# A change to a kernel

A Trainium2 kernel in Tile for eight cores. Each change is traced through the code before it is run; then its result is given, and at the end why.

## The inputs

From the reference program:

~~~python
kernel_name = 'mk_decoder_preln_d1_seqx_r4_1612eb'
~~~

The reference program's inputs, by name, type and shape, before any split over the cores:

~~~text
x: bfloat16 [16, 256, 512]
ctx_2048: bfloat16 [16, 256, 512]
L0_attn_Wq: bfloat16 [512, 512]
L0_attn_bq: bfloat16 [512]
L0_attn_Wk: bfloat16 [512, 512]
L0_attn_bk: bfloat16 [512]
L0_attn_Wv: bfloat16 [512, 512]
L0_attn_bv: bfloat16 [512]
L0_attn_Wo: bfloat16 [512, 512]
L0_attn_bo: bfloat16 [512]
L0_attn_slopes: bfloat16 [16]
L0_xattn_ssm_kernel: bfloat16 [32, 512]
L0_xattn_D: bfloat16 [32]
L0_ffn_router_gate: bfloat16 [8, 512]
L0_ffn_expert_gate_up: bfloat16 [8, 512, 512]
L0_ffn_expert_down: bfloat16 [8, 256, 512]
~~~

## The kernel

This version passes the check below.

~~~python
import numpy as np
import ml_dtypes
import concourse.bass as bass
from concourse import mybir
from concourse.replica_groups import get_cc_xor_peer_info
BF = mybir.dt.bfloat16
F32 = mybir.dt.float32
ALU = mybir.AluOpType
ACT = mybir.ActivationFunctionType
GROUPS = [list(range(8))]
EPS = 1e-5
def input_shard_spec():
    c = ("core_a", "core_b", "hbm")
    return {"x": (c, None, None), "ctx_2048": (c, None, None)}
def view(ap, off, dims):
    return bass.AP(ap.tensor, ap.offset + off, [list(ap.ap[0])] + [list(d) for d in dims])
def kernel(tc, ins, outs):
    nc = tc.nc
    out = outs[0]
    X = ins["x"][:, :, :].rearrange("b (h p) e -> p (b h) e", p=128)
    C = ins["ctx_2048"][:, :, :].rearrange("b (h p) e -> p (b h) e", p=128)
    j = np.arange(128)[:, None]
    x3 = np.arange(384)[None, :]
    const_np = np.concatenate([np.eye(128), -np.abs(j - x3 + 128)], axis=1).astype(ml_dtypes.bfloat16)
    const_d = nc.inline_tensor(const_np, name="const_ia")
    sel_np = np.zeros((8, 8, 128), np.float32)
    for e in range(8):
        sel_np[e, e, :] = 1.0
    sel_d = nc.inline_tensor(sel_np.reshape(8, 1024).astype(ml_dtypes.bfloat16), name="const_sel")
    kpad_d = nc.dram_tensor("kpad", [32, 640], BF)
    with tc.sbuf_pool(name="one", bufs=1) as one, \
         tc.sbuf_pool(name="s4", bufs=10) as s4, \
         tc.sbuf_pool(name="rot", bufs=2) as rot, \
         tc.sbuf_pool(name="small", bufs=1) as small, \
         tc.tile_pool(name="dr", bufs=1, space=bass.MemoryType.DRAM) as dr, \
         tc.psum_pool(name="psc", bufs=3) as psc, \
         tc.psum_pool(name="ptp", bufs=2) as ptp, \
         tc.psum_pool(name="pac", bufs=3) as pac:
        def t4(name):
            return s4.tile([128, 2112], BF, name=name, tag="s4k")
        def sc(name):
            return psc.tile([128, 512], F32, name=name, tag="sc")
        def acc(name):
            return pac.tile([128, 512], F32, name=name, tag="acc")
        def tp(name, dt=BF):
            return ptp.tile([128, 512], dt, name=name, tag="tp")
        xt = one.tile([128, 4, 512], BF, name="xt")
        nc.sync.dma_start(out=xt[:, 0:2, :], in_=X[:, 0:2, :])
        cst = one.tile([128, 512], BF, name="cst")
        nc.scalar.dma_start(out=cst[:], in_=const_d[:, :])
        kp = small.tile([32, 640], BF, name="kp")
        slp = small.tile([128, 16], BF, name="slp")
        nc.scalar.dma_start(out=slp[:], in_=ins["L0_attn_slopes"][:].partition_broadcast(128))
        nc.gpsimd.memset(kp[:, 0:128], 0.0)
        brow = small.tile([8, 128], BF, name="brow")
        nc.gpsimd.dma_start(out=brow[0:4, :], in_=ins["L0_attn_bq"][:].rearrange("(c p) -> c p", p=128))
        nc.gpsimd.dma_start(out=brow[4:8, :], in_=ins["L0_attn_bk"][:].rearrange("(c p) -> c p", p=128))
        ident = cst[:, 0:128]
        A = cst[:, 128:512]
        wn = {}
        def load_w(nm, eng):
            t = t4("wn" + nm)
            eng.dma_start(out=t[:, 0:2048].rearrange("p (c e) -> p c e", c=4),
                          in_=ins["L0_attn_W" + nm][:, :].rearrange("(c p) e -> p c e", p=128))
            wn[nm] = t[:, 0:2048].rearrange("p (c e) -> p c e", c=4)
        load_w("q", nc.scalar)
        load_w("k", nc.sync)
        load_w("v", nc.sync)
        bv = small.tile([128, 512], BF, name="bv")
        nc.scalar.dma_start(out=bv[:], in_=ins["L0_attn_bv"][:].partition_broadcast(128))
        nc.sync.dma_start(out=xt[:, 2:4, :], in_=X[:, 2:4, :])
        dcol = small.tile([32, 1], BF, name="dcol")
        nc.scalar.dma_start(out=kp[:, 128:640], in_=ins["L0_xattn_ssm_kernel"][:, :])
        nc.scalar.dma_start(out=dcol[:], in_=ins["L0_xattn_D"][:].rearrange("(p o) -> p o", o=1))
        ct = rot.tile([128, 4, 512], BF, name="ct", tag="ct", bufs=1)
        nc.sync.dma_start(out=ct[:], in_=C)
        rg = small.tile([8, 512], BF, name="rg")
        nc.scalar.dma_start(out=rg[:], in_=ins["L0_ffn_router_gate"][:, :])
        bo = small.tile([128, 512], BF, name="bo")
        nc.scalar.dma_start(out=bo[:], in_=ins["L0_attn_bo"][:].partition_broadcast(128))
        sel = small.tile([8, 8, 128], BF, name="sel")
        nc.scalar.dma_start(out=sel[:], in_=sel_d[:, :].rearrange("k (e m) -> k e m", e=8))
        mhalf = small.tile([128, 1], F32, name="mhalf")
        nc.vector.memset(mhalf[:], -0.5)
        slf = small.tile([128, 16], F32, name="slf")
        BI = one.tile([128, 16, 384], F32, name="BI")
        def ln_front(src, uid):
            st = rot.tile([128, 6], F32, name="st" + uid, tag="st", bufs=4)
            mv = rot.tile([128, 2], F32, name="mv" + uid, tag="mv", bufs=4)
            rs = rot.tile([128, 1], F32, name="rs" + uid, tag="rs", bufs=4)
            nc.vector.bn_stats(out=st[:], in_=src)
            nc.vector.bn_aggr(out=mv[:], in_=st[:])
            nc.vector.tensor_scalar_add(out=mv[:, 1:2], in0=mv[:, 1:2], scalar1=EPS)
            nc.gpsimd.tensor_tensor(out=rs[:], in0=mv[:, 1:2], in1=mhalf[:], op=ALU.pow)
            return mv, rs
        def ln_back(src, dst, stats):
            mv, rs = stats
            return nc.vector.tensor_scalar(out=dst, in0=src, scalar1=mv[:, 0:1], scalar2=rs[:],
                                           op0=ALU.subtract, op1=ALU.mult)
        def layernorm(src, dst, uid):
            return ln_back(src, dst, ln_front(src, uid))
        cnt = [0]
        def copy(dst, src):
            cnt[0] += 1
            if cnt[0] % 2:
                nc.vector.tensor_copy(out=dst, in_=src)
            else:
                nc.scalar.copy(out=dst, in_=src)
        def transpose4(srcs, name, pool=None):
            ps = tp(name) if pool is None else pool.tile([128, 512], BF, name=name, tag="acc")
            for k in range(4):
                nc.tensor.transpose(out=ps[:, k * 128:(k + 1) * 128], in_=srcs[k], identity=ident)
            return ps
        xT = t4("xT")[:, 0:2048].rearrange("p (c t) -> p c t", c=4)
        xb = one.tile([128, 4, 512], F32, name="xb")
        def ln1(b):
            ts = range(2 * b, 2 * b + 2)
            stats = [ln_front(xt[:, t, :], f"a{t}") for t in ts]
            for t in ts:
                xh = rot.tile([128, 512], BF, name="xh", tag="ln", bufs=3)
                ln_back(xt[:, t, :], xh[:], stats[t - 2 * b])
                ps = transpose4([xh[:, k * 128:(k + 1) * 128] for k in range(4)], "trx")
                copy(xT[:, :, t * 128:(t + 1) * 128], ps[:].rearrange("p (c t) -> p c t", c=4))
        wT = {}
        def make_wT(nm, fb):
            if fb == 0:
                wT[nm] = t4("wT" + nm)[:, 0:2048].rearrange("p (c t) -> p c t", c=4)
            ps = transpose4([wn[nm][:, fb, eb * 128:(eb + 1) * 128] for eb in range(4)], "trw", pac if nm in "kv" else None)
            copy(wT[nm][:, :, fb * 128:(fb + 1) * 128], ps[:].rearrange("p (c t) -> p c t", c=4))
        SC = 32.0 ** -0.5
        QT = t4("QT")[:, 0:2048].rearrange("p (c t) -> p c t", c=4)
        KT = t4("KT")[:, 0:2048].rearrange("p (c t) -> p c t", c=4)
        V = t4("V")[:, 0:2112].rearrange("p (t h d) -> p t h d", t=4, h=16)
        bcol = small.tile([128, 8], F32, name="bcol")
        rT = small.tile([128, 4, 8], BF, name="rT")
        def qk(b, fb):
            if b == 0:
                make_wT("q", fb)
                make_wT("k", fb)
            ps = sc("psqk")
            for k, nm in enumerate("qk"):
                for eb in range(4):
                    nc.tensor.matmul(ps[:, k * 256:(k + 1) * 256], lhsT=wT[nm][:, eb, fb * 128:(fb + 1) * 128],
                                     rhs=xT[:, eb, b * 256:(b + 1) * 256], start=(eb == 0), stop=(eb == 3))
            nc.vector.tensor_scalar(out=QT[:, fb, b * 256:(b + 1) * 256], in0=ps[:, 0:256], scalar1=bcol[:, fb:fb + 1],
                                    scalar2=SC, op0=ALU.add, op1=ALU.mult)
            nc.scalar.activation(out=KT[:, fb, b * 256:(b + 1) * 256], in_=ps[:, 256:512], func=ACT.Identity,
                                 bias=bcol[:, 4 + fb:5 + fb])
        def vproj(b):
            for t in range(2 * b, 2 * b + 2):
                ps = acc("psv")
                for eb in range(4):
                    nc.tensor.matmul(ps[:], lhsT=xT[:, eb, t * 128:(t + 1) * 128], rhs=wT["v"][:, eb, :],
                                     start=(eb == 0), stop=(eb == 3))
                nc.vector.tensor_add(out=V[:, t, :, 0:32], in0=ps[:].rearrange("p (h d) -> p h d", h=16),
                                     in1=bv[:].rearrange("p (h d) -> p h d", h=16))
        def bias_strip(h):
            if h % 2:
                nc.scalar.activation(out=BI[:, h, :], in_=A, func=ACT.Identity, scale=slf[:, h:h + 1])
            else:
                nc.vector.tensor_scalar(out=BI[:, h, :], in0=A, scalar1=slf[:, h:h + 1], scalar2=None, op0=ALU.mult)
        def to_ext(dst, ps, b, half):
            src = ps[:].rearrange("p (l h i) -> p l h i", l=4, h=16)
            d = dst[:, half * 16:(half + 1) * 16, :, b, :].rearrange("p h l i -> p l h i")
            copy(d[:, :, :, 0:8], src)
            nc.gpsimd.tensor_copy(out=d[:, :, :, 8:12], in_=d[:, :, :, 0:4])
        cx = one.tile([128, 32, 4, 2, 12], BF, name="cx")
        Y = one.tile([128, 32, 4, 2, 36], BF, name="Y")
        NCH = 8
        HC = 32 // NCH
        Ts = {}
        def load_T(b, ch):
            Ts[b, ch] = rot.tile([128, HC, 512], BF, name="T", tag="T", bufs=2)
            nc.sync.dma_start(out=Ts[b, ch][:], in_=bass.AP(kpad_d[:, :].tensor, ch * HC * 640 + 1,
                                                            [[1, 128], [640, HC], [1, 512]]))
        def context_steps(b):
            for t in range(2 * b, 2 * b + 2):
                cr = rot.tile([128, 512], BF, name="cr", tag="cr", bufs=2)
                nc.gpsimd.tensor_copy(out=cr[:], in_=view(ct[:, t, :], 511, [[-1, 512]]))
                ps = transpose4([cr[:, (3 - k) * 128:(4 - k) * 128] for k in range(4)], "trc")
                to_ext(cx, ps, t // 2, t % 2)
                yield 0.4
        def conv_steps(b, ch):
            T = Ts[b, ch]
            for hp in range(HC // 2):
                ps = acc("psy")
                h0 = ch * HC + 2 * hp
                for hh in range(2):
                    h = h0 + hh
                    kv = rot.tile([128, 4, 5, 8], BF, name="kv", tag="kv", bufs=4)
                    eng = nc.vector if h % 4 == 0 else nc.gpsimd
                    c = cx[:, h, :, b]
                    eng.tensor_mul(out=kv[:], in0=view(c, 0, [[24, 4], [0, 5], [1, 8]]),
                                   in1=view(c, 0, [[24, 4], [1, 5], [1, 8]]))
                    kvh = kv[:].rearrange("p m d i -> p m (d i)")
                    for d in range(4):
                        nc.tensor.matmul(ps[:, hh * 144 + d * 36:hh * 144 + 144],
                                         lhsT=T[:, 2 * hp + hh, d * 128:(d + 1) * 128],
                                         rhs=kvh[:, 0:4 - d, 0:36], start=(d == 0), stop=(d == 3))
                nc.scalar.copy(out=Y[:, h0:h0 + 2, :, b, :],
                               in_=ps[:, 0:288].rearrange("p (h l c) -> p h l c", h=2, l=4))
                yield 0.45
        Wgu = one.tile([128, 8, 4, 512], BF, name="Wgu")
        Wd = one.tile([128, 8, 2, 512], BF, name="Wd")
        def load_ffn():
            for e in range(8):
                nc.sync.dma_start(out=Wgu[:, e], in_=ins["L0_ffn_expert_gate_up"][e].rearrange("(c p) n -> p c n", p=128))
                nc.sync.dma_start(out=Wd[:, e], in_=ins["L0_ffn_expert_down"][e].rearrange("(c p) n -> p c n", p=128))
        qx = one.tile([128, 32, 4, 2, 12], BF, name="qx")
        w8 = small.tile([128, 4, 8], BF, name="w8")
        o = xt
        gat = dr.tile([4, 8, 128, 512], BF, name="gat")
        late = {}
        def late_tiles():
            late["ctxT"] = QT
            late["hsT"] = KT
        def attn_head(b, g, k, O):
            h = g * 4 + k
            r = k * 32
            ps = sc("pss")
            S = rot.tile([128, 2, 256], F32, name="S", tag="S", bufs=3)
            P = rot.tile([128, 2, 256], BF, name="P", tag="P", bufs=3)
            mn = rot.tile([128, 2], F32, name="mn", tag="mn", bufs=6)
            for ib in range(2):
                nc.tensor.matmul(ps[:, ib * 256:(ib + 1) * 256],
                                 lhsT=QT[r:r + 32, g, b * 256 + ib * 128: b * 256 + (ib + 1) * 128],
                                 rhs=KT[r:r + 32, g, b * 256:(b + 1) * 256], start=True, stop=True)
            for ib in range(2):
                nc.vector.tensor_tensor_reduce(out=S[:, ib, :], in0=ps[:, ib * 256:(ib + 1) * 256],
                                               in1=BI[:, h, 128 - 128 * ib:384 - 128 * ib], scale=-1.0, scalar=3.0e38,
                                               op0=ALU.add, op1=ALU.min, accum_out=mn[:, ib:ib + 1])
                nc.scalar.activation(out=P[:, ib, :], in_=S[:, ib, :], func=ACT.Exp, scale=-1.0, bias=mn[:, ib:ib + 1])
            pt = tp("ptr")
            for ib in range(2):
                for jb in range(2):
                    nc.tensor.transpose(out=pt[:, (ib * 2 + jb) * 128:(ib * 2 + jb + 1) * 128],
                                        in_=P[:, ib, jb * 128:(jb + 1) * 128], identity=ident)
            PT = rot.tile([128, 4, 128], BF, name="PT", tag="PT", bufs=3)
            copy(PT[:].rearrange("p a b -> p (a b)"), pt[:])
            for ib in range(2):
                for jb in range(2):
                    nc.tensor.matmul(O[:, (ib * 4 + k) * 33:(ib * 4 + k + 1) * 33], lhsT=PT[:, ib * 2 + jb, :],
                                     rhs=V[:, b * 2 + jb, h, :], start=(jb == 0), stop=(jb == 1))
        def attn_steps(b):
            for g in range(4):
                O = acc("O")
                for k in range(4):
                    if b == 0 and g < 3:
                        bias_strip(4 * g + 4 + k)
                    attn_head(b, g, k, O)
                    yield 1.0
                attn_end(b, g, O)
                yield 0.3
        def attn_end(b, g, O):
            o3 = O[:, 0:264].rearrange("p (h d) -> p h d", h=8)
            rec = rot.tile([128, 8], F32, name="rec", tag="rec", bufs=4)
            nc.vector.reciprocal(out=rec[:], in_=o3[:, :, 32])
            cth = rot.tile([128, 256], BF, name="cth", tag="cth", bufs=3)
            nc.vector.tensor_mul(out=cth[:].rearrange("p (h d) -> p h d", h=8), in0=o3[:, :, 0:32],
                                 in1=view(rec[:], 0, [[1, 8], [0, 32]]))
            pst = tp("trctx")
            for ib in range(2):
                nc.tensor.transpose(out=pst[:, ib * 128:(ib + 1) * 128], in_=cth[:, ib * 128:(ib + 1) * 128], identity=ident)
            copy(late["ctxT"][:, g, b * 256:(b + 1) * 256], pst[:, 0:256])
        def post_steps(b):
            for ib in range(2):
                t = b * 2 + ib
                ps = acc("pso")
                for eb in range(4):
                    nc.tensor.matmul(ps[:], lhsT=late["ctxT"][:, eb, t * 128:(t + 1) * 128], rhs=wT["o"][:, eb, :],
                                     start=(eb == 0), stop=(eb == 3))
                nc.vector.tensor_add(out=xb[:, t, :], in0=ps[:], in1=xb[:, t, :])
                q = rot.tile([128, 512], BF, name="q", tag="ln", bufs=3)
                layernorm(xb[:, t, :], q[:], f"b{t}")
                yield 1.1
                pst = transpose4([q[:, k * 128:(k + 1) * 128] for k in range(4)], "trq")
                to_ext(qx, pst, b, ib)
                yield 0.4
        def xattn_steps(t):
                b, half = t // 2, t % 2
                PR = [t4(f"PR{n}")[:, 0:2048].rearrange("p (t l h i) -> p t h l i", t=4, l=4, i=8) for n in range(2)]
                Yb = Y[:, half * 16:(half + 1) * 16, :, b, :]
                qb = qx[:, half * 16:(half + 1) * 16, :, b, :]
                for d in range(1, 4):
                    nc.vector.tensor_mul(out=PR[0][:, d - 1], in0=Yb[:, :, :, 8 * d:8 * d + 8], in1=qb[:, :, :, d:d + 8])
                for i in (0, 4):
                    nc.vector.tensor_mul(out=PR[0][:, 3, :, :, i:i + 4], in0=Yb[:, :, :, 32:36], in1=qb[:, :, :, 4 - i:8 - i])
                nc.vector.tensor_mul(out=PR[1][:, 0], in0=Yb[:, :, :, 0:8], in1=qb[:, :, :, 0:8])
                for d in range(1, 4):
                    nc.vector.tensor_mul(out=PR[1][:, d, :, :, d:8], in0=Yb[:, :, :, 8 * d:8 * d + 8 - d],
                                         in1=qb[:, :, :, 0:8 - d])
                    nc.vector.tensor_mul(out=PR[1][:, d, :, :, 0:d], in0=Yb[:, :, :, 8 * d + 8 - d:8 * d + 8],
                                         in1=qb[:, :, :, 8 - d:8])
                yield 2.0
                ps = acc("psx")
                for lb in range(4):
                    for k in range(8):
                        lt = PR[k // 4][:, k % 4, :, lb, :].rearrange("p h i -> p (h i)")
                        nc.tensor.matmul(ps[:, lb * 128:(lb + 1) * 128], lhsT=lt, rhs=ident,
                                         start=(k == 0), stop=(k == 7))
                nc.vector.tensor_add(out=xb[:, t, :], in0=ps[:], in1=xb[:, t, :])
                hs = rot.tile([128, 512], BF, name="hs", tag="ln", bufs=3)
                layernorm(xb[:, t, :], hs[:], f"c{t}")
                yield 2.5
                pst = transpose4([hs[:, k * 128:(k + 1) * 128] for k in range(4)], "trh")
                copy(late["hsT"][:, :, t * 128:(t + 1) * 128], pst[:].rearrange("p (c t) -> p c t", c=4))
                psl = tp("psl", F32)
                for fb in range(4):
                    nc.tensor.matmul(psl[:, 0:8], lhsT=late["hsT"][:, fb, t * 128:(t + 1) * 128], rhs=rT[:, fb, :],
                                     start=(fb == 0), stop=(fb == 3))
                lg = rot.tile([128, 8], F32, name="lg", tag="lg", bufs=4)
                nc.vector.tensor_copy(out=lg[:], in_=psl[:, 0:8])
                m8 = rot.tile([128, 8], F32, name="m8", tag="m8", bufs=4)
                nc.vector.max(out=m8[:], in_=lg[:])
                dd = rot.tile([128, 4], F32, name="dd", tag="dd", bufs=4)
                nc.vector.tensor_sub(out=dd[:, 0:1], in0=m8[:, 0:1], in1=m8[:, 1:2])
                nc.scalar.activation(out=dd[:, 1:2], in_=dd[:, 0:1], func=ACT.Tanh, scale=0.5)
                nc.vector.tensor_scalar(out=dd[:, 2:3], in0=dd[:, 1:2], scalar1=-0.5, scalar2=0.5, op0=ALU.mult, op1=ALU.add)
                g1 = rot.tile([128, 8], F32, name="g1", tag="g1", bufs=4)
                g2 = rot.tile([128, 8], F32, name="g2", tag="g2", bufs=4)
                nc.vector.tensor_scalar(out=g1[:], in0=lg[:], scalar1=m8[:, 1:2], scalar2=dd[:, 2:3], op0=ALU.is_ge, op1=ALU.mult)
                nc.vector.tensor_scalar(out=g2[:], in0=lg[:], scalar1=m8[:, 0:1], scalar2=dd[:, 1:2], op0=ALU.is_ge, op1=ALU.mult)
                nc.vector.tensor_add(out=w8[:, t, :], in0=g1[:], in1=g2[:])
                yield 0.8
        def moe_steps(t, tanh):
            psw = tp("psw")
            nc.tensor.transpose(out=psw[0:8, 0:128], in_=w8[:, t, :], identity=ident)
            wT8 = rot.tile([8, 128], BF, name="wT8", tag="wT8", bufs=2)
            nc.vector.tensor_copy(out=wT8[:], in_=psw[0:8, 0:128])
            wb = rot.tile([128, 8, 128], BF, name="wb", tag="wb", bufs=2)
            for e4 in range(2):
                ps = tp("psb", F32)
                for k in range(4):
                    nc.tensor.matmul(ps[:, k * 128:(k + 1) * 128], lhsT=sel[:, 4 * e4 + k, :], rhs=wT8[:], start=True, stop=True)
                nc.scalar.mul(out=wb[:, 4 * e4:4 * e4 + 4, :], in_=ps[:].rearrange("p (e t) -> p e t", e=4), mul=0.5 if tanh else 1.0)
            yield 0.6
            ac = acc("acc")
            for e in range(8):
                ps = sc("psg")
                for gu in range(2):
                    for blk in range(2):
                        for fb in range(4):
                            nc.tensor.matmul(ps[:, (gu * 2 + blk) * 128:(gu * 2 + blk + 1) * 128],
                                             lhsT=Wgu[:, e, fb, blk * 256 + gu: blk * 256 + 256: 2],
                                             rhs=late["hsT"][:, fb, t * 128:(t + 1) * 128],
                                             start=(fb == 0), stop=(fb == 3))
                sg = rot.tile([128, 256], BF, name="sg", tag="sg", bufs=3)
                if tanh:
                    th = rot.tile([128, 256], F32, name="th", tag="th", bufs=2)
                    nc.scalar.activation(out=th[:], in_=ps[:, 0:256], func=ACT.Tanh, scale=0.5)
                    nc.vector.scalar_tensor_tensor(out=sg[:], in0=th[:], scalar=1.0, in1=ps[:, 0:256],
                                                   op0=ALU.add, op1=ALU.mult)
                else:
                    nc.scalar.activation(out=sg[:], in_=ps[:, 0:256], func=ACT.Silu)
                sw = rot.tile([128, 256], BF, name="sw", tag="sw", bufs=3)
                nc.gpsimd.tensor_mul(out=sw[:].rearrange("p (k t) -> p k t", k=2), in0=sg[:].rearrange("p (k t) -> p k t", k=2),
                                     in1=view(wb[:, e, :], 0, [[0, 2], [1, 128]]))
                h = rot.tile([128, 256], BF, name="h", tag="h", bufs=3)
                nc.vector.tensor_mul(out=h[:], in0=ps[:, 256:512], in1=sw[:])
                for blk in range(2):
                    nc.tensor.matmul(ac[:], lhsT=h[:, blk * 128:(blk + 1) * 128], rhs=Wd[:, e, blk, :],
                                     start=(e == 0 and blk == 0), stop=(e == 7 and blk == 1))
                yield 1.7
            nc.vector.tensor_add(out=o[:, t, :], in0=ac[:], in1=xb[:, t, :])
            send_out(cc, t)
            yield 0.1
        def send_out(cc, t):
            b, ib = t // 2, t % 2
            rows = slice(ib * 128, ib * 128 + 128)
            for arm in tc.SwitchCoreId([mybir.EngineType.Pool, mybir.EngineType.SP]):
                r = arm.logical % 8
                if r == 0:
                    cc.wait_entry_barrier(synchronizes=[])
                    n = 0
                    for k in range(1, 8):
                        n += bin(get_cc_xor_peer_info(arm.logical + k, k, node_id_4=arm.node_id_4).peer_dma_mask).count("1")
                    cc.wait_inc(cc.sems[t], n, acquire=[gat[t]])
                    for k in range(1, 8):
                        nc.sync.dma_start(out=out[2 * k + b, rows, :], in_=gat[t, k])
                else:
                    peer = get_cc_xor_peer_info(arm.logical, r, node_id_4=arm.node_id_4)
                    cc.remote_dma(gat[t, r], o[:, t, :], remote_sem=cc.sems[t], pid=peer.peer_pid,
                                  routing_id=peer.peer_routing_id, dma_engine_mask=peer.peer_dma_mask)
            nc.scalar.dma_start(out=out[b, rows, :], in_=o[:, t, :])
        def qkv1_steps():
            ln1(1)
            yield 1.0
            for fb in range(4):
                qk(1, fb)
                yield 1.1
            vproj(1)
            yield 2.0
            for t in range(4):
                nc.gpsimd.tensor_add(out=xb[:, t, :], in0=xt[:, t, :], in1=bo[:])
            for fb in range(4):
                make_wT("o", fb)
                yield 0.3
        def ctx_steps(b):
            for ch in range(2):
                load_T(b, ch)
            yield from context_steps(b)
            for ch in range(NCH):
                if ch >= 2:
                    load_T(b, ch)
                yield from conv_steps(b, ch)
        def chain(*gens):
            for g in gens:
                yield from g
        def merge(*streams):
            live = [[start, 0.0, total, length, start, g] for g, start, length, total in streams]
            while live:
                live.sort(key=lambda v: v[0])
                v = live[0]
                try:
                    v[1] += next(v[5])
                    v[0] = v[4] + v[3] * v[1] / v[2]
                except StopIteration:
                    live.remove(v)
        with tc.collective(replica_groups=GROUPS, shared_outs=[gat[:]], sems=4) as cc:
            warm = small.tile([128, 1], F32, name="warm")
            nc.scalar.activation(out=warm[:], in_=mhalf[:], func=ACT.Exp)
            ET = mybir.EngineType
            with tc.manual_schedule(engines={ET.DVE, ET.Pool, ET.Activation}):
                ln1(0)
                nc.gpsimd.tensor_copy(out=slf[:], in_=slp[:])
                nc.gpsimd.memset(V[:, :, :, 32:33], 1.0)
                psb = tp("psb0")
                nc.tensor.transpose(out=psb[:, 0:8], in_=brow[:], identity=ident[0:8, 0:8])
                nc.vector.tensor_copy(out=bcol[:], in_=psb[:, 0:8])
                for g in range(4):
                    qk(0, g)
                    make_wT("v", g)
                    bias_strip(g)
                vproj(0)
                nc.vector.tensor_add(out=kp[:, 128:129], in0=kp[:, 128:129], in1=dcol[:])
                nc.sync.dma_start(out=kpad_d[:, :], in_=kp[:])
            psr = tp("psr0")
            for k in range(4):
                nc.tensor.transpose(out=psr[:, 8 * k:8 + 8 * k], in_=rg[:, k * 128:(k + 1) * 128], identity=ident[0:8, 0:8])
            nc.vector.tensor_copy(out=rT[:].rearrange("p a b -> p (a b)"), in_=psr[:, 0:32])
            load_w("o", nc.sync)
            late_tiles()
            load_ffn()
            merge((attn_steps(0), 0, 17, 17.2), (chain(qkv1_steps(), ctx_steps(0)), 0.5, 17, 17))
            merge((chain(post_steps(0), xattn_steps(0), xattn_steps(1)), 0, 18, 13.6),
                  (attn_steps(1), 0, 30, 17.2),
                  (chain(post_steps(1), xattn_steps(2), xattn_steps(3)), 31, 28, 13.6),
                  (ctx_steps(1), 0, 24, 8),
                  (moe_steps(0, True), 17, 19, 14.4), (moe_steps(1, True), 36, 16, 14.4),
                  (moe_steps(2, False), 52, 14, 14.4), (moe_steps(3, False), 66, 14, 14.4))
~~~

## The check

Each version is built for the chip and then run in the instruction-level simulator with its race detector on. The run must end, and the outputs must be finite and agree with the reference within bounds. A version can fail by a data race, a semaphore race, a deadlock, NaN or inf, wrong values, a read of memory that it has not written, or a refusal by the build. The simulator fills memory that was never written with NaN and refuses most reads of bytes that still belong to an earlier tile. Tile gives a tile its slot at its first write; tiles of one tag take their slots in the order in which the code first writes them, while other ready work may be reordered; a deadlock over slots is found when the kernel is built.

## Change 1, to the kernel above

~~~diff
--- before.py
+++ after.py
@@ -133,8 +133,8 @@
         V = t4("V")[:, 0:2112].rearrange("p (t h d) -> p t h d", t=4, h=16)
         bcol = small.tile([128, 8], F32, name="bcol")
         rT = small.tile([128, 4, 8], BF, name="rT")
-        def qk(b, fb):
-            if b == 0:
+        def qk(b, fb, w=True):
+            if b == 0 and w:
                 make_wT("q", fb)
                 make_wT("k", fb)
             ps = sc("psqk")
@@ -218,7 +218,7 @@
             h = g * 4 + k
             r = k * 32
             ps = sc("pss")
-            S = rot.tile([128, 2, 256], F32, name="S", tag="S", bufs=3)
+            S = ps[:].rearrange("p (a b) -> p a b", a=2)
             P = rot.tile([128, 2, 256], BF, name="P", tag="P", bufs=3)
             mn = rot.tile([128, 2], F32, name="mn", tag="mn", bufs=6)
             for ib in range(2):
@@ -243,6 +243,9 @@
                                      rhs=V[:, b * 2 + jb, h, :], start=(jb == 0), stop=(jb == 1))
         def attn_steps(b):
             for g in range(4):
+                if b == 0 and g < 3:
+                    qk(0, g + 1)
+                    yield 1.0
                 O = acc("O")
                 for k in range(4):
                     if b == 0 and g < 3:
@@ -417,21 +420,37 @@
                 except StopIteration:
                     live.remove(v)
         with tc.collective(replica_groups=GROUPS, shared_outs=[gat[:]], sems=4) as cc:
+            ET = mybir.EngineType
+            zz = small.tile([128, 512], BF, name="zz")
             warm = small.tile([128, 1], F32, name="warm")
-            nc.scalar.activation(out=warm[:], in_=mhalf[:], func=ACT.Exp)
-            ET = mybir.EngineType
-            with tc.manual_schedule(engines={ET.DVE, ET.Pool, ET.Activation}):
-                ln1(0)
-                nc.gpsimd.tensor_copy(out=slf[:], in_=slp[:])
-                nc.gpsimd.memset(V[:, :, :, 32:33], 1.0)
+            with tc.manual_schedule(engines={ET.DVE, ET.Pool, ET.Activation, ET.PE}):
+                nc.vector.memset(zz[:], 0.0)
+                nc.scalar.activation(out=warm[:], in_=mhalf[:], func=ACT.Exp)
+                pz = sc("pz")
+                for k in range(11):
+                    nc.tensor.matmul(pz[:], lhsT=zz[:, 0:128], rhs=zz[:], start=(k == 0), stop=(k == 10))
+                stats = [ln_front(xt[:, t, :], f"a{t}") for t in range(2)]
+                xh = [rot.tile([128, 512], BF, name="xh", tag="ln", bufs=3) for t in range(2)]
+                for t in range(2):
+                    ln_back(xt[:, t, :], xh[t][:], stats[t])
+                make_wT("q", 0)
+                for t in range(2):
+                    ps = transpose4([xh[t][:, k * 128:(k + 1) * 128] for k in range(4)], "trx")
+                    copy(xT[:, :, t * 128:(t + 1) * 128], ps[:].rearrange("p (c t) -> p c t", c=4))
+                make_wT("k", 0)
                 psb = tp("psb0")
                 nc.tensor.transpose(out=psb[:, 0:8], in_=brow[:], identity=ident[0:8, 0:8])
                 nc.vector.tensor_copy(out=bcol[:], in_=psb[:, 0:8])
+                make_wT("v", 0)
+                make_wT("v", 1)
+                qk(0, 0, False)
+                make_wT("v", 2)
+                make_wT("v", 3)
+                nc.gpsimd.tensor_copy(out=slf[:], in_=slp[:])
+                nc.gpsimd.memset(V[:, :, :, 32:33], 1.0)
+                vproj(0)
                 for g in range(4):
-                    qk(0, g)
-                    make_wT("v", g)
                     bias_strip(g)
-                vproj(0)
                 nc.vector.tensor_add(out=kp[:, 128:129], in0=kp[:, 128:129], in1=dcol[:])
                 nc.sync.dma_start(out=kpad_d[:, :], in_=kp[:])
             psr = tp("psr0")
@@ -441,7 +460,7 @@
             load_w("o", nc.sync)
             late_tiles()
             load_ffn()
-            merge((attn_steps(0), 0, 17, 17.2), (chain(qkv1_steps(), ctx_steps(0)), 0.5, 17, 17))
+            merge((attn_steps(0), 0, 20, 20.2), (chain(qkv1_steps(), ctx_steps(0)), 4, 17, 17))
             merge((chain(post_steps(0), xattn_steps(0), xattn_steps(1)), 0, 18, 13.6),
                   (attn_steps(1), 0, 30, 17.2),
                   (chain(post_steps(1), xattn_steps(2), xattn_steps(3)), 31, 28, 13.6),
~~~

### Trace

1. The hunks, in order.
- `qk(b, fb, w=True)` makes the `wT["q"]`/`wT["k"]` build skippable for b == 0.
- `S` becomes a view of the PSUM tile `ps` (tag "sc", one 2 KiB bank, 3 slots). The SBUF tag "S" disappears.
- `attn_steps(0)` gains `qk(0, g + 1)` for g = 0, 1, 2, each followed by `yield 1.0`.
- The prologue adds `zz` (1 KiB per partition) and 11 matmuls into `pz`. It inlines ln1(0), puts PE in the manual schedule, and runs `qk` only for fb = 0.
- The first merge becomes (0, 20, 20.2) for attention and (4, 17, 17) for `qkv1_steps`/`ctx_steps`.

2. Prologue warm matmuls: is an operand unwritten? `nc.vector.memset(zz[:], 0.0)` fills zz[128, 512] before PE reads `zz[:, 0:128]` and `zz[:]`. The output `pz` is 128 x 512 fp32, 2048 bytes, exactly one bank. It opens with `start=(k == 0)` and nobody reads it. `mhalf` is set earlier for `warm`. This closes.

3. Prologue reads, with PE now in written order.
- `stats` covers xt tiles 0 and 1. Two `xh` tiles take two of the three "ln" slots, and both are written by `ln_back` before the transposes.
- `make_wT("q", 0)` uses wnq and creates the wTq tile, filling columns 0:128 of each eb block.
- The two `transpose4(..., "trx")` results fill xT columns 0:256.
- `make_wT("k", 0)` fills wTk columns 0:128.
- `bcol` comes from `psb` before `qk(0, 0, False)`.
- All four `make_wT("v", .)` calls precede `vproj(0)`.
- `slf` is copied before `bias_strip`.

At the tp tag (2 slots), each tile's reader follows it directly, so no wait cycle appears. After this block wTq and wTk hold only fb = 0; columns 128:512 are unwritten.

4. S in PSUM. `tensor_tensor_reduce` writes `S[:, ib, :]` over the same 256 fp32 columns that it takes as `in0`, element for element, with only one tensor input from PSUM (BI is in SBUF). Output is fp32, a legal 4-byte PSUM write. ACT then reads the same half while DVE may start the other half: same bank, different engines. The Trainium skill's PSUM page says two engines in one bank and quadrant collide even at disjoint columns. Here both accesses are to one tile, and Tile serializes same-bank pairs of two engines within a tensor, so the order is generated. Both score matmuls are issued before the reduces and have start=True on disjoint columns, with no accumulation over them. This closes.

5. Slots of tag "s4k" (10).
- First writes cover wnq, wnk, wnv, xT, wTq, wTk, wTv, QT, KT and V: ten tiles, so every one is on a fresh slot.
- wno is the eleventh. wnv is finished after `make_wT("v", 3)`.
- If the slot given were wnq's instead, its last reader is `make_wT("q", 3)` in attention. That work needs no SP transfer queued behind wno, so no cycle shows in the lines.

6. Does each `qk(1, fb)` come after the `qk(0, fb)` that builds its weights? The merge key is start + length * done / total.

Attention: factor 20/20.2 = 0.990.
- At key 0 `qk(0, 1)` is traced, giving key 0.99.
- Heads are traced at 0.99, 1.98, 2.97 and 3.96. `attn_end` is traced at 4.95, and its 0.3 makes 5.3 units, key 5.25.
- At 5.25 `qk(0, 2)` is traced. Then four heads and `attn_end` bring the sum to 10.6 units, key 10.50.
- At 10.50 `qk(0, 3)` is traced.
- Sum check: 5.3 * 3 + 4.3 = 20.2, which matches the constant.

Second stream: key 4 + done.
- `ln1(1)` at 4.0.
- `qk(1, 0)` at 5.0, `qk(1, 1)` at 6.1, `qk(1, 2)` at 7.2, `qk(1, 3)` at 8.3.
- `vproj(1)` at 9.4, `make_wT("o", 0)` at 11.4.

For fb = 0 the weights come from the prologue, for fb = 1 from key 0 (before 6.1), and for fb = 2 from 5.25 (before 7.2). For fb = 3 the read is traced at 8.3 and the write at 10.50, more than two units too late.

7. Can any line close that last pair? In `qk(1, 3)`, `if b == 0 and w:` is false, so it builds nothing. Its matmuls read `lhsT=wT[nm][:, eb, fb * 128:(fb + 1) * 128]`, which is columns 384:512 of each eb block of wTq and wTk. The only writer is `copy(wT[nm][:, :, fb * 128:(fb + 1) * 128], ...)` with fb = 3, reached through `qk(0, 3)`. The dictionary entry exists from fb = 0, so Python raises nothing. Tile takes dependencies from access history, so a read traced before the write gets no wait on it; the later write waits on the read instead. By step 5 the slots are fresh, so these bytes have never been written and hold the simulator's NaN fill. The result would go on into `QT[:, 3, 256:512]` and `KT[:, 3, 256:512]`, and so into the g = 3 heads of `attn_steps(1)`.

8. Remaining places. The g heads of b = 0 have QT/KT chunk g from `qk(0, g)` one round earlier. `attn_end(0, g)` overwrites `QT[:, g, 0:256]` after its four heads have been traced, while `qk(0, g + 1)` writes another chunk. `bias_strip(4 * g + 4 + k)` runs a round ahead of its reader. `make_wT("o", ...)` at 11.4 follows `qk(0, 3)`.

9. Weighing. The PSUM in-place S and the manual PE order find closing lines. The merge order does not: `qk(1, 3)` reads weight blocks that `qk(0, 3)` fills only later, whatever the timing. The expected failure is a read of never-written SBUF. NaN in the output would be the same fault's consequence.

Verdict before the run: it reads memory that it has not written, or goes out of bounds (chance of passing: 4 in 100).

### Result

The version read memory that it had not written, or went out of bounds.

~~~text
concourse.bass_interp.WorkerFailure: Worker process crashed during simulation: 1 (exit code 1), 2 (exit code 1), 3 (exit code 1), 4 (exit code 1), 5 (exit code 1), 6 (exit code 1), 7 (exit code 1), 8 (exit code 1)
Worker 1 raised RuntimeError: Attempt to read data for sbuf tensor wTq_205 (id: 46) accessed memory that's uninitialized
(The other workers' errors are in this exception's `raised`, and on stderr.)
~~~

## Trying a fix

Steps 6 and 7 found it: `wTq_205` (id 46) in worker 1's message is the weight tile whose fb = 3 block `qk(1, 3)` reads at key 8.3, while `qk(0, 3)` fills it at 10.50. The second stream must start above 6.2; `wTk` has the same gap.

~~~diff
--- before.py
+++ after.py
@@ -461,5 +461,5 @@
             late_tiles()
             load_ffn()
-            merge((attn_steps(0), 0, 20, 20.2), (chain(qkv1_steps(), ctx_steps(0)), 4, 17, 17))
+            merge((attn_steps(0), 0, 20, 20.2), (chain(qkv1_steps(), ctx_steps(0)), 7, 17, 17))
             merge((chain(post_steps(0), xattn_steps(0), xattn_steps(1)), 0, 18, 13.6),
                   (attn_steps(1), 0, 30, 17.2),
~~~

With start 7, `qk(1, fb)` falls at 8.0, 9.1, 10.2 and 11.3, behind weight builds at the prologue, 0, 5.25 and 10.50. The build of `wTo` moves to 14.4, after the last reads of `wnq` and `wnk`, so a slot is free for it. No tile is added. What remains is a fault hidden by the crash, in the in-place PSUM `S` or the PE order of the prologue, which looks unlikely. Chance of passing: 88 in 100.

The patched version passed the check.

The run confirms that tracing `qk(1, 3)` at 11.3, after `qk(0, 3)` at 10.50, removes the unwritten read; the patched version was not run on a chip. The patch cures the fault and keeps every hunk, but the second stream is interleaved from key 7 instead of from key 4. "must start above 6.2" holds only for a cure by the start key: with the start left at 4, building block 3 of `wTq` and `wTk` before key 8.3 would also serve. No run tested the remaining hunks alone.

## Why change 1 failed

The rule comes from the code and the message: Tile orders accesses as traced, so an earlier-traced read gets no wait on a later write. The original kernel was protected by its prologue, which called `qk(0, g)` for all four g before `merge` started.

On a chip (not run) the same program order would feed leftover bytes into `QT[:, 3, 256:512]` and then into attention, so a chip would be harmed too.

The trace in hindsight. The forecast was right. Step 6 decided it by running both merge keys, and step 7 closed off any other writer. Step 5 left open which slot `wno` takes. The patched version keeps `S` as a view of `ps` and the written PE order of the prologue, so the simulator accepts the accesses that steps 3 and 4 closed; that says nothing about the chip.

To carry over. When a build step is moved from a prologue into one of several interleaved generator streams, compute the merge key of each write and of every reader in the other streams, last index included, and see that each write is traced before its readers.
